# Transformer block: attention, layer norms and top-2 routed expert feed-forward

A Trainium2 kernel in raw Bass, and a series of changes to it. Each change is traced through the code, then its result is given.

Attention runs as a software pipeline over four batches and four head groups: PE fills PSUM banks, ACT takes exponentials, DVE reduces and normalises, and Pool handles row statistics and low-order weight parts. The last batch's attention tail uses `TB`, which is PSUM banks 5 and 6: `ao_T` writes a bank, `ao_columns` copies it to `XT1`, `out_proj` overwrites it, and `post` adds it to `XB`. The expert phase then walks 39 tiles of 128 routed rows; Pool picks each tile's rows and gathers them three tiles ahead, PE and ACT and DVE run the gate, up and down products, and Pool adds the results into DRAM. The first 17 tiles hold only rows of the first three batches, so the last batch's normalisation and routing run beside them. All order between engines comes from counting semaphores and explicit `wait_ge` calls.

## The inputs

The reference program's inputs, by name, type and shape:

~~~text
L0_attn_x: float32 [4, 512, 256]
L0_attn_w_attn: float32 [256, 768]
L0_attn_b_attn: float32 [768]
L0_attn_w_proj: float32 [256, 256]
L0_attn_b_proj: float32 [256]
L0_ffn_router_w: float32 [8, 256]
L0_ffn_ws: float32 [8, 1024, 256]
L0_ffn_w2s: float32 [8, 256, 512]
~~~

## The kernel

This version passes the check below. Parts that the changes do not touch are left out, as marked.

~~~python
import concourse.bass as bass
from concourse import mybir
from contextlib import ExitStack
import numpy as np
F32 = mybir.dt.float32
BF16 = mybir.dt.bfloat16
F16 = mybir.dt.float16
I32 = mybir.dt.int32
U32 = mybir.dt.uint32
ALU = mybir.AluOpType
ACT = mybir.ActivationFunctionType
AX = mybir.AxisListType
P = 128
B, T, E = 4, 512, 256
H, HD = 16, 16
NTOK = B * T
NTT = NTOK // P
TT = T // P
KC = E // P
NG = 4
GH = H // NG
NU = B * NG
PARTS = 3
QPART = [0, 0, 0, 1, 2, 1]
KPART = [0, 1, 2, 0, 0, 1]
QRUNS = ((0, 0, 1), (1, 0, 1), (2, 0, 3), (5, 1, 1))
KRUNS = ((0, 0, 3), (3, 0, 1), (4, 0, 2))
SK = HD * len(QPART)
MPARTS = 2
SKM = SK + MPARTS * GH
NX, FF, TOPK = 8, 512, 2
REGION = NTOK
NTILES = NTOK * TOPK // P + NX - 1
TRIO = 3
NTAB = P
NLIST = NTILES + TRIO
NEARLY = ((B - 1) * T * TOPK - NX * (P - 1) + P - 1) // P
NLATE = NTILES - NEARLY
NSLOT = P
NCOL = NX * (REGION // P) + NTILES
ROW = E + TOPK
EPS = 1e-5
LOW = -3e38
XSCALE = 2.0 ** 11
WSCALE = 2.0 ** 15
UNIT = FF
NUNIT = KC * NX * 2
SPARE = 2 * UNIT
NSG, NTG = 10, 5
# ... lines 50 to 52 left out
    def step(self):
        self.n += 1
        return self.n
def block_kernel(nc, x, xT, w_attn, b_attn, w_proj, b_proj, router_wT, w1T, w2T, cos_sin, cf, cb, kones, tokid, unused, out):
    ctx = ExitStack()
    with ctx:
        def sb(name, shape, dt=F32):
            return ctx.enter_context(nc.sbuf_tensor(name, shape, dt))
        def sem(name):
            return ctx.enter_context(nc.semaphore(name))
        def dram(name, shape, dt):
            return nc.dram_tensor(name, shape, dt, kind="Internal").ap()
# ... lines 65 to 69 left out
        CF = sb("CF", [P, cf.shape[1]])
# ... lines 71 to 73 left out
        CB = sb("CB", [P, 8 * P], BF16)
        identb, maskT, tri, onesb = (CB[:, n * P:(n + 1) * P] for n in range(4))
        maskS = CB[:, 4 * P:8 * P]
        WP = sb("WP", [P, 2, E])
        RW = sb("RW", [P, KC, NX])
        BP = sb("BP", [P, E])
        VR = sb("VR", [P, NTT, E])
# ... lines 81 to 84 left out
        IDH = sb("IDH", [P, P], F16)
        ONESF = sb("ONESF", [P, P])
        SQ = sb("SQ", [P, KC * NX])
        WLO = sb("WLO", [P, UNIT])
        F2 = [sb(f"F2{n}", [P, 1]) for n in range(2)]
        ROOT = [sb(f"ROOT{n}", [P, 1]) for n in range(2)]
        HALF = sb("HALF", [P, 1])
        SW = sb("SW", [P, 1])
        CW = sb("CW", [P, 1])
        TOK = sb("TOK", [P, NTT], I32)
        TAB = sb("TAB", [1, 2, NLIST], I32)
        DUMP = sb("DUMP", [P, 2], I32)
        KQ = [sb(f"KQ{g}", [P, 2, GH, T], BF16) for g in range(NG)]
        K, Q = ([KQ[g][:, n, :, :] for g in range(NG)] for n in range(2))
        W2 = [KQ[g][:, :, :, :].rearrange("p a h t -> p (a h t)").bitcast(F32) for g in range(2)]
        W2 += [sb(f"W2{g}", [P, NX * E])[:, :] for g in range(2, 4)]
        VA = [sb(f"VA{p}", [P, TT, GH, 2 * HD]) for p in range(2)]
        O = sb("O", [P, T])
        PT = [sb(f"PT{n}", [P, 2 * T]) for n in range(NTG)]
        RC = sb("RC", [P, TT, GH, 1])
        AO = sb("AO", [P, TT, E])
        MX = [sb(f"MX{p}", [P, GH, TT]) for p in range(2)]
        NM = sb("NM", [P, 2, TT, GH])
        NP = [sb(f"NP{p}", [P, TT, MPARTS * GH], BF16) for p in range(2)]
        XB = sb("XB", [P, TT, E])
        ST6 = sb("ST6", [P, TT, 6])
        MV = sb("MV", [P, TT, 2])
        VE = sb("VE", [P, TT, 1])
        RS = sb("RS", [P, TT, 1])
        MHALF = sb("MHALF", [P, 1])
        XT1 = sb("XT1", [P, TT, KC, P])
        LG = sb("LG", [P, TT, NX])
        MVX = sb("MVX", [P, TT, 8])
        MIX = sb("MIX", [P, TT, 8], U32)
        MIF = sb("MIF", [P, TT, 8])
        OH = [sb(f"OH{k}", [P, TT, NX]) for k in range(TOPK)]
        MC = sb("MC", [P, TT, NX], BF16)
        MRUN = sb("MRUN", [P, NX], BF16)
        MSUM = sb("MSUM", [P, NX])
        DL = sb("DL", [P, TT])
        EX = sb("EX", [P, TT])
        SM = sb("SM", [P, TT])
        RK = sb("RK", [P, TT, NX])
        RKO = [sb(f"RKO{k}", [P, TT, NX]) for k in range(TOPK)]
        SLF = sb("SLF", [P, TT, TOPK])
        S8, C8, V8, TL = (sb(n, [P, TT, TOPK]) for n in ("S8", "C8", "V8", "TL"))
        TF = sb("TF", [P, TT])
        DF = sb("DF", [P, 1])
# ... lines 133 to 135 left out
        SHIFT = sb("SHIFT", [P, P])
        ACC = sb("ACC", [P, NCOL])
        SLI = sb("SLI", [P, TT, TOPK], I32)
        CODE, BIT = (sb(n, [P, NCOL], I32) for n in ("CODE", "BIT"))
        TD = sb("TD", [P, NCOL, 1 + TOPK], I32)
        TDF = TD[:, :, :].bitcast(F32)
        WA = W1[:, 0:2304].rearrange("p (k f) -> p k f", k=3)
        WR = W1[:, 2304:3840].rearrange("p (k f) -> p k f", k=3)
        RT = W1[:, 3840:4096].rearrange("p (k f) -> p k f", k=2)
        RTMP = W1[:, 4096:5120].rearrange("p (k f) -> p k f", k=4)
        XTB = [W1[:, 5120 + 1024 * n:6144 + 1024 * n].rearrange("p (k t) -> p k t", k=KC) for n in range(B)]
        QF = [W1[:, 9216 + 512 * n:9728 + 512 * n] for n in range(4)]
        R1 = [W1[:, 11264 + 512 * n:11776 + 512 * n] for n in range(4)]
        PB = [W1[:, 13312 + 768 * n:14080 + 768 * n].bitcast(BF16).rearrange("p (r t) -> p r t", r=3) for n in range(4)]
        BC = sb("BC", [P, 4])
        ONE = sb("ONE", [P, 1])
        EX0 = sb("EX0", [P, 1])
        XGR = [Q[3].rearrange("p h t -> p (h t)").bitcast(F32)[:, ROW * n:ROW * n + ROW] for n in range(3)]
        XG = [rows[:, 0:E].bitcast(F16) for rows in XGR]
        XGW = [rows[:, E:ROW] for rows in XGR]
        XGT = [PT[1][:, 256 * n:256 * n + 256].bitcast(F16).rearrange("p (r k t) -> p r k t", r=2, k=KC) for n in range(3)]
        SIL, HH = PT[2][:, 0:512], PT[2][:, 512:1024]
        HT = PT[3][:, 0:512].rearrange("p (k t) -> p k t", k=4)
        YS = [PT[4][:, 256 * n:256 * n + 256] for n in range(3)]
        IDXA = sb("IDXA", [P, NTILES, 1 + TOPK], I32)
        PICK = IDXA[:, :, :].bitcast(F32)
        WT = sb("WT", [P, TOPK])
        WS = sb("WS", [P, NTILES])
        NF = sb("NF", [P, NX])
        GE = sb("GE", [P, NX, 16])
        NT = sb("NT", [P, NX])
        CT = sb("CT", [P, NX])
        FT = sb("FT", [P, NX])
        TAKEN = sb("TAKEN", [P, NX])
        STEPS = sb("STEPS", [P, NX])
        LEFT = sb("LEFT", [P, NX])
        G8 = sb("G8", [P, NX, NX])
        GJ, GP = (XT1[0:1, :, :, :].rearrange("p n k t -> p (n k t)")[:, n * NLIST * NX:(n + 1) * NLIST * NX].rearrange("p (j e) -> p j e", e=NX) for n in range(2))
        EJ = sb("EJ", [1, NLIST])
        PJ = sb("PJ", [1, NLIST])
        RJ = sb("RJ", [1, NLIST])
        PS = ctx.enter_context(nc.psum_tensor("PS", [P, 8, 512], F32))
# ... lines 178 to 181 left out
        MISC = bank[7]
# ... lines 183 to 186 left out
        s_const, s_rope, s_x = sem("s_const"), sem("s_rope"), [sem(f"s_x{b}") for b in range(B)]
        s_sync = {n: sem("a_" + n) for n in ("init", "one", "dve", "wr", "bias", "bc", "ps", "vps", "qf", "h", "r", "m", "l", "v", "rb")}
        a = s_sync
        s_pb = [sem(f"s_pb{c}") for c in range(4)]
        names = ("S", "Sf", "np", "pool", "qm", "ST", "exp", "pv", "va", "ocp", "ot", "rc", "nrm",
                 "mt", "at", "atc", "ap", "res", "x1", "xb", "tp", "xt", "lgp", "lg", "mc", "rkp", "rk", "mrun", "dve", "dl", "ex",
                 "ab", "tm", "tacc", "dec", "cp", "cnt", "var", "rs", "wts", "tab", "xh", "xl", "sq", "sqp", "f2", "root", "sc", "hi", "lo", "lop")
        s = {n: sem("b_" + n) for n in names}
        s_kq = [sem(f"s_kq{g}") for g in range(NG)]
        s_w1 = [sem(f"s_w1{n}") for n in range(NUNIT // 4)]
        s_xb, s_x1w, s_rows, s_w = sem("s_xb"), sem("s_x1w"), sem("s_rows"), sem("s_w")
        f = {n: sem("c_" + n) for n in ("xt", "xgt", "g", "u", "sil", "h", "th", "ht", "yp", "ys", "ws")}
        s_g = [sem(f"s_xg{q}") for q in range(TRIO)]
        s_acc = sem("s_acc")
        G, U, XP, HP, YP = bank[0], bank[1], bank[2], bank[3], bank[4]
        XPh = XP.bitcast(F16)
        def nth(j):
            return 16 * (j // TRIO + 1)
        block = ctx.enter_context(nc.Block())
        V_AFTER = ((0, 1), (2, 3), (4, 5), (6, 7))
# ... lines 207 to 214 left out
        def _(sp):
# ... lines 216 to 226 left out
            sp.wait_ge(a["init"], 1)
            sp.dma_start(x1_dram[NTOK:NTOK + P, :], AO[:, 0:2, :].rearrange("p n f -> p (n f)")[:, 0:ROW]).then_inc(s_zero, 16)
            sp.dma_start(acc_dram[NTOK:NTOK + P, :], AO[:, 0, :]).then_inc(s_zero, 16)
        @block.scalar
        def _(act):
# ... lines 232 to 259 left out
        def _(dve):
            t = Tally()
            def link(ins):
                ins.then_inc(a["dve"], 1)
                dve.wait_ge(a["dve"], t.step())
            dve.memset(AO[:, 0:2, :], 0.0).then_inc(a["init"], 1)
            dve.memset(ONE[:, :], 1.0).then_inc(a["one"], 1)
            dve.memset(MHALF[:, :], -0.5)
            dve.memset(HALF[:, :], 0.5)
            dve.memset(ONESF[:, :], 1.0)
            dve.memset(SQ[:, :], 0.0).then_inc(s["sq"], 1)
            dve.memset(MRUN[:, :], 0.0).then_inc(s["mrun"], 1)
            for p in range(2):
# ... lines 273 to 358 left out
        ST_AT = {0: 0, 2: 1, 4: 2, 6: 3, 8: 4}
        PV_AT = {1: 2, 7: 0, 9: 1}
        OT_AT = 3
        MAXT_AT = 3
        AT_AT = {(2, 5): 0, (2, 9): 1}
        OUT_AT = {(2, 7): 0, (3, 1): 1}
        POST_AT = {(2, 8): 0, (3, 2): 1}
        XT_AT = {(3, 6): 0, (3, 8): 1}
        LOGITS_AT, GATE_AT, RANKS_AT = (0, 1), (0, 6), (0, 9)
        ROUTE_AT = {(0, 2): 0, (0, 3): 1, (0, 4): 2, (0, 5): 3, (0, 6): 4, (0, 7): 5, (1, 0): 6, (1, 1): 7, (1, 2): 8, (1, 3): 9, (1, 4): 10,
                    (1, 5): 11, (1, 6): 12, (1, 7): 13, (2, 1): 14}
        SLOTS_AT = (2, 0)
        SQUARES_AT = {(0, 1, 9): (0, 2), (0, 2, 1): (2, 3), (0, 2, 5): (3, 4), (0, 3, 1): (4, 6), (0, 3, 9): (6, 7), (1, 0, 1): (7, 9),
# ... lines 372 to 374 left out
        END_GATE_AT, END_RANKS_AT, END_COUNT_AT, END_SLOTS_AT, END_ROWS_AT = (0, 5), (0, 6), (0, 9), (1, 3), (0, 9)
        END_ROUTE_AT = {(0, 2): (0, 1), (0, 3): (2, 3), (0, 4): (4, 5), (0, 6): (6, 7), (0, 7): (8, 9), (0, 8): (10, 11, 12, 13), (1, 4): (14, 15)}
        HIGH_AT = {(2, 0, 1): 0, (2, 0, 5): 1, (2, 1, 1): 2, (2, 1, 5): 3, (2, 2, 1): 4, (2, 2, 6): 5, (2, 3, 1): 6, (2, 3, 5): 7,
# ... lines 378 to 380 left out
        POOL_LOW = {(2, 0): (0, 1), (2, 1): (2, 3), (2, 2): (4,), (2, 3): (6,), (3, 0): (8, 9), (3, 1): (10, 11), (3, 2): (12,), (3, 3): (14,),
                    (4, 0): (16, 18), (4, 1): (22,)}
        POOL_UNITS = sum(POOL_LOW.values(), ())
        LOW_AT = {(2, 2, 7): (5,), (2, 3, 7): (7,), (3, 2, 7): (13,), (3, 3, 7): (15,), (4, 0, 5): (17,), (4, 1, 1): (19, 20, 21),
# ... lines 385 to 393 left out
        TB = bank[5:7]
# ... lines 395 to 441 left out
        def _(pool):
# ... lines 443 to 463 left out
            def inverse_std(b, h):
                two = slice(2 * h, 2 * h + 2)
                settle(pool, s["var"], b * 2 + h + 1)
                link(pool.tensor_scalar(VE[:, two, :], MV[:, two, 1:2], EPS, XSCALE ** -2, ALU.add, ALU.mult))
                pool.tensor_tensor(RS[:, two, :], VE[:, two, :], MHALF[:, :].unsqueeze(1).broadcast_to([P, 2, 1]), ALU.pow).then_inc(s["rs"], 1)
            def normal_rows(b, h):
                settle(pool, s["rs"], b * 2 + h + 1)
                for n in (2 * h, 2 * h + 1):
                    last = pool.tensor_scalar(X1[:, n, :], XB[:, n, :], MV[:, n, 0:1], RS[:, n, :], ALU.subtract, ALU.mult)
                last.then_inc(s["x1"], 1)
            def x1_low(b):
                pool.wait_ge(s["x1"], b * 2 + 2)
                pool.wait_ge(s["xh"], b + 1)
                pool.tensor_tensor(X1P[:, :, E:2 * E], X1[:, :, :], X1P[:, :, 0:E], ALU.subtract).then_inc(s["xl"], 1)
# ... lines 478 to 481 left out
            def scales():
                pool.wait_ge(s["f2"], 1)
                pool.tensor_tensor(ROOT[0][:, :], F2[1][:, :], MHALF[:, :], ALU.pow)
                pool.tensor_tensor(ROOT[1][:, :], F2[1][:, :], HALF[:, :], ALU.pow).then_inc(s["root"], 1)
                pool.wait_ge(s["root"], 1)
                pool.tensor_scalar(SW[:, :], ROOT[0][:, :], WSCALE, None, ALU.mult).then_inc(s["sc"], 1)
                pool.tensor_scalar(CW[:, :], ROOT[1][:, :], 1.0 / (WSCALE * XSCALE), None, ALU.mult).then_inc(s["sc"], 1)
                pool.wait_ge(s["sc"], 2)
            def weights_low(u):
                pool.wait_ge(s["hi"], u + 1)
                link(pool.tensor_scalar(WLO[:, :], W1[:, SPARE + u * UNIT:SPARE + (u + 1) * UNIT], SW[:, :], None, ALU.mult))
                pool.tensor_tensor(w1h[:, (2 * u + 1) * UNIT:(2 * u + 2) * UNIT], WLO[:, :], w1h[:, 2 * u * UNIT:(2 * u + 1) * UNIT],
                                   ALU.subtract).then_inc(s["lop"], 1)
                pool.wait_ge(s["lop"], on_pool(u))
            pool.wait_ge(s_const, 11 * 16)
            pool.wait_ge(a["v"], 8)
            def step(b, k, tails=True, routing=True):
                if live(b, k, 1):
                    fill_v(b, k)
                if k < 3:
                    lows(b, k)
                if tails and k >= 2:
                    inverse_std(b - 1, k - 2)
                if tails and k == 3:
                    normal_rows(b - 1, 1)
                    lows(b, k)
                if live(b, k, 0):
                    maxima(b, k)
                if not early(b, k, NG) and k == 1:
                    residual(b - 1)
                if tails and k == 2:
                    normal_rows(b - 1, 0)
                if tails and k == 3:
                    x1_low(b - 1)
# ... lines 516 to 529 left out
            lows(B, 1)
            def pick(j):
                column = pool.value_load(TAB[0:1, 0, j:j + 1], min_val=0, max_val=NCOL - 1)
                pool.tensor_copy(IDXA[:, j, :], TD[:, bass.ds(column, 1), :].rearrange("p o c -> p (o c)")).then_inc(s["cp"], 1)
            def gather(j):
                q = j % TRIO
                pool.wait_ge(s["cp"], j + 1)
                if j >= TRIO:
                    pool.wait_ge(f["xt"], j - TRIO + 1)
                    pool.wait_ge(f["ws"], j - TRIO + 1)
                rows = x1_dram[0:(B - 1) * T, :] if j < NEARLY else x1_dram
                pool.indirect_dma_start(XGR[q], None, rows, bass.IndirectOffsetOnAxis(ap=IDXA[:, j, 0:1], axis=0)).then_inc(s_g[q], 16)
            def add_result(j):
                pool.wait_ge(f["ys"], j + 1)
                if j:
                    pool.wait_ge(s_acc, j * 16)
                pool.indirect_dma_start(acc_dram, bass.IndirectOffsetOnAxis(ap=IDXA[:, j, 0:1], axis=0), YS[j % TRIO], None,
                                        compute_op=ALU.add).then_inc(s_acc, 16)
            pool.wait_ge(s["tab"], 1)
            pool.wait_ge(s["dec"], 1)
            for j in range(TRIO):
                pick(j)
            pool.wait_ge(s_rows, 16 * (B - 1))
            pool.wait_ge(s_x1w, 16 * (B - 1))
            pool.wait_ge(s_zero, 2 * 16)
            pool.wait_ge(s["ST"], NU * NTG)
            for j in range(TRIO):
                gather(j)
            for h in range(2):
                inverse_std(B - 1, h)
                normal_rows(B - 1, h)
            for j in range(TRIO, NEARLY):
                pick(j)
            for j in range(NTILES):
                n = j + TRIO
                if n == NEARLY:
                    pool.wait_ge(s["tab"], 2)
                    pool.wait_ge(s["dec"], 2)
                    pool.wait_ge(s_rows, 16 * B)
                    pool.wait_ge(s_x1w, 16 * B)
                if n < NTILES:
                    if n >= NEARLY:
                        pick(n)
                    gather(n)
                if j:
                    add_result(j - 1)
            add_result(NTILES - 1)
        @block.scalar
        def _(act):
            def exps(b, k, n):
                v = b * NG + k - 2
                act.wait_ge(s["ST"], v * NTG + n + 1)
                after(early(b, k, 3), (act, s["pv"], (v - 1) * 3 + (1, 1, 2, 2, 3)[n]))
                act.activation(PT[n][:, :], STb[slot_of(k, n)].rearrange("p a n -> p (a n)"), ACT.Exp).then_inc(s["exp"], 1)
            def outputs(b, k):
                act.wait_ge(s["pv"], (b * NG + k - 3) * 3 + 3)
                act.activation(O[:, :], Ob, ACT.Copy).then_inc(s["ocp"], 1)
            def ao_columns(b, h, src):
                act.wait_ge(s["at"], b * 2 + h + 1)
                act.activation(XT1[:, 2 * h:2 * h + 2, :, :].rearrange("p n k t -> p (n k t)"), src, ACT.Copy).then_inc(s["atc"], 1)
            def x1_columns(b, h, src):
                act.wait_ge(s["tp"], b * 2 + h + 1)
                act.activation(XT1[:, 2 * h:2 * h + 2, :, :].rearrange("p n k t -> p (n k t)"), src, ACT.Copy, scale=1.0 / XSCALE).then_inc(s["xt"], 1)
            def gate_exp(b):
                act.wait_ge(s["dl"], b + 1)
                act.activation(EX[:, :], DL[:, :], ACT.Exp).then_inc(s["ex"], 1)
# ... lines 596 to 600 left out
            def squares(c):
# ... lines 602 to 604 left out
                act.activation(W1[:, 0:SPARE], W1[:, bass.ds(SPARE + c * 2 * UNIT, 2 * UNIT)], ACT.Square,
                               accum_out=SQ[:, bass.ds(c, 1)]).then_inc(s["sq"], 1)
            def weights_high(units):
                for u in range(*units):
                    if u == 0:
                        act.wait_ge(s["sc"], 2)
                    if u - 2 in POOL_UNITS:
                        act.wait_ge(s["lop"], on_pool(u - 2))
                    elif u >= 2:
                        act.wait_ge(s["lo"], u - 1 - on_pool(u - 2))
                    act.activation(w1h[:, 2 * u * UNIT:(2 * u + 1) * UNIT], W1[:, SPARE + u * UNIT:SPARE + (u + 1) * UNIT], ACT.Copy,
                                   scale=SW[:, :]).then_inc(s["hi"], 1)
            def x1_high(b):
                act.wait_ge(s["x1"], b * 2 + 2)
                if b:
                    act.wait_ge(s_rows, 16 * b)
                act.activation(X1P[:, :, 0:E], X1[:, :, :], ACT.Copy).then_inc(s["xh"], 1)
            def store_rows(b):
                act.wait_ge(s["xl"], b + 1)
                act.wait_ge(s["wts"], b + 1)
                act.dma_start(x1_dram[b * T:(b + 1) * T, :].rearrange("(n p) f -> p n f", p=P), X1S[:, :, :]).then_inc(s_rows, 16)
            def store_x1(b):
                act.wait_ge(s["x1"], b * 2 + 2)
                act.dma_start(acc_dram[bass.ds(b * T, T), :].rearrange("(n p) f -> p n f", p=P), X1[:, :, :]).then_inc(s_x1w, 16)
            def step(b, k, tails=True, routing=True):
                for n in range(NSG):
                    if n in ST_AT and live(b, k, 2):
                        exps(b, k, ST_AT[n])
                    if n == 1 and live(b, k, 3):
                        outputs(b, k)
                    if n == MAXT_AT and live(b, k, 1):
                        max_rows(b, k)
                    if routing and (k, n) == (END_GATE_AT if last_steps(b) else GATE_AT):
                        gate_exp(b - 2)
                    if (b, k, n) in SQUARES_AT:
                        for c in range(*SQUARES_AT[b, k, n]):
                            squares(c)
                    if (b, k, n) in HIGH_AT:
                        weights_high((HIGH_AT[b, k, n], HIGH_AT[b, k, n] + 1))
                    if b >= 2 and (k, n) == STORE_AT:
                        store_x1(b - 2)
                        act.dma_start(XB[:, :, :], x[(b - 1) * T:b * T, :].rearrange("(n p) f -> p n f", p=P)).then_inc(s_xb, 16)
                    if routing and (k, n) == (END_ROWS_AT if last_steps(b) else ROWS_AT):
                        store_rows(b - 2)
                    if tails and (k, n) in AT_AT:
                        ao_columns(b - 1, AT_AT[k, n], MISC)
                    if tails and (k, n) in XT_AT:
                        x1_columns(b - 1, XT_AT[k, n], MISC)
                    if tails and (k, n) == X1_HIGH_AT:
                        x1_high(b - 1)
# ... lines 655 to 659 left out
            for b in range(2, B):
                for k in range(NG):
                    step(b, k)
            for k in range(3):
                step(B, k, tails=False)
            act.activation(EX0[:, :], ONE[:, :], ACT.Silu)
            for h in range(2):
                ao_columns(B - 1, h, TB[h])
            def columns(j):
                act.wait_ge(f["xt"], j + 1)
                act.activation(XGT[j % TRIO].rearrange("p r k t -> p (r k t)"), XPh[:, 0:2 * E], ACT.Copy).then_inc(f["xgt"], 1)
            def silu(j):
                act.wait_ge(f["g"], j + 1)
                act.activation(SIL, G, ACT.Silu, scale=CW[:, :]).then_inc(f["sil"], 1)
            def result(j):
                act.wait_ge(f["yp"], j + 1)
                act.wait_ge(f["ws"], j + 1)
                if j >= TRIO:
                    act.wait_ge(s_acc, (j - TRIO + 1) * 16)
                act.activation(YS[j % TRIO], YP[:, 0:E], ACT.Copy, scale=WS[:, j:j + 1]).then_inc(f["ys"], 1)
            columns(0)
            for j in range(NTILES):
                if j + 1 < NTILES:
                    columns(j + 1)
                silu(j)
                if j:
                    result(j - 1)
                if j == 2:
                    for h in range(2):
                        x1_columns(B - 1, h, TB[h])
                    x1_high(B - 1)
                elif j == 3:
                    store_x1(B - 1)
                elif j == 4:
                    gate_exp(B - 1)
                elif j == 6:
                    store_rows(B - 1)
            result(NTILES - 1)
        @block.vector
        def _(dve):
            t = Tally()
            def link(ins):
# ... lines 702 to 713 left out
            def normalise(b, k):
# ... lines 715 to 720 left out
                dve.tensor_tensor(AO[:, :, g * GH * HD:(g + 1) * GH * HD].rearrange("p i (h d) -> p i h d", d=HD), Ot[:, :, :, 0:HD],
                                  RC[:, :, :, :].broadcast_to([P, TT, GH, HD]), ALU.mult).then_inc(s["nrm"], 1)
            def post(b, h, src):
                dve.wait_ge(s["ap"], b * 2 + h + 1)
                if h == 0:
                    dve.wait_ge(s["xb"], b + 1)
                two = slice(2 * h, 2 * h + 2)
                dve.tensor_tensor(XB[:, two, :], src.rearrange("p (n f) -> p n f", n=2), XB[:, two, :], ALU.add).then_inc(s["res"], 1)
                dve.wait_ge(s["res"], b * 2 + h + 1)
                for n in (2 * h, 2 * h + 1):
                    last = dve.bn_stats(ST6[:, n, :], XB[:, n, :])
                link(last)
                for n in (2 * h, 2 * h + 1):
                    last = dve.bn_aggr(MV[:, n, :], ST6[:, n, :])
                last.then_inc(s["var"], 1)
            def mark(ins):
                ins.then_inc(s["dve"], 1)
                return t.step()
            done = {}
            def route(r, part):
                if part == 0:
                    dve.wait_ge(s["lgp"], r + 1)
# ... lines 743 to 855 left out
            def entries(first, count):
                link(dve.scalar_tensor_tensor(RJ[:, 0:count], EJ[:, 0:count], float(REGION // P), PJ[:, 0:count], ALU.mult, ALU.add))
                link(dve.tensor_copy(TAB[:, 0, first:first + count], RJ[:, 0:count]))
                dve.tensor_scalar(TAB[:, 1, first:first + count], EJ[:, 0:count], float(NX - 1), None, ALU.min).then_inc(s["tab"], 1)
            def late_table(part):
                if part == 0:
                    dve.wait_ge(s["cnt"], 2)
                    link(dve.tensor_copy(NF[:, :], MISC[:, 0:NX]))
                    link(dve.tensor_tensor(GE[:, :, :], NF[:, :].unsqueeze(2).broadcast_to([P, NX, 16]),
                                           thr16.unsqueeze(1).broadcast_to([P, NX, 16]), ALU.is_gt))
                    link(dve.tensor_reduce(NT[:, :], GE[:, :, :], AX.X, ALU.add))
                elif part == 1:
                    link(dve.tensor_tensor(LEFT[:, :], NT[:, :], TAKEN[:, :], ALU.subtract))
                    dve.tensor_tensor(NT[:, :], LEFT[:, :], STEPS[:, :], ALU.subtract)
                    link(dve.tensor_tensor(G8[:, :, :], tri8.rearrange("p (a b) -> p a b", a=NX),
                                           LEFT[:, :].unsqueeze(1).broadcast_to([P, NX, NX]), ALU.mult))
                    link(dve.tensor_reduce(CT[:, :], G8[:, :, :], AX.X, ALU.add))
                elif part == 2:
                    places(NEARLY, NLATE)
                elif part == 3:
                    link(dve.tensor_tensor(GP[:, 0:NLATE, :], GJ[:, 0:NLATE, :], NT[0:1, :].unsqueeze(1).broadcast_to([1, NLATE, NX]), ALU.mult))
                    link(dve.tensor_reduce(PJ[:, 0:NLATE], GP[:, 0:NLATE, :], AX.X, ALU.add))
                    link(dve.tensor_tensor(PJ[:, 0:NLATE], jidx[0:1, 0:NLATE], PJ[:, 0:NLATE], ALU.subtract))
                elif part == 4:
                    link(dve.tensor_scalar(PJ[:, 0:NLATE], PJ[:, 0:NLATE], TAKEN[0:1, 0:1], None, ALU.add))
                    entries(NEARLY, NLATE)
            def x1_low(b):
                settle(dve, s["xh"], b + 1)
                dve.tensor_tensor(X1P[:, :, E:2 * E], X1[:, :, :], X1P[:, :, 0:E], ALU.subtract).then_inc(s["xl"], 1)
            def step(b, k, tails=True, routing=True):
                for n in range(NSG):
                    if live(b, k, 0):
                        reduces(b, k, n)
                    if n == OT_AT + 1 and live(b, k, 3):
                        normalise(b, k)
                    if tails and (k, n) in POST_AT:
                        post(b - 1, POST_AT[k, n], MISC)
                    if routing and not last_steps(b) and (k, n) in ROUTE_AT:
                        route(b - 2, ROUTE_AT[k, n])
                    if last_steps(b) and (k, n) in END_ROUTE_AT:
                        for part in END_ROUTE_AT[k, n]:
                            route(b - 2, part)
                    if last_steps(b) and (k, n) == END_COUNT_AT:
                        early_table()
                    if (b, k, n) in LOW_AT:
                        weights_low(LOW_AT[b, k, n])
# ... lines 902 to 915 left out
            for b in range(2, B):
                for k in range(NG):
                    if (b, k) == (2, 0):
                        dve.wait_ge(s["sqp"], 1)
                        link(dve.tensor_reduce(F2[0][:, :], bank[0][:, 0:KC * NX], AX.X, ALU.add))
                        dve.tensor_scalar(F2[1][:, :], F2[0][:, :], 1e-30, None, ALU.max).then_inc(s["f2"], 1)
                    step(b, k)
            for k in range(3):
                step(B, k, tails=False)
            for h in range(2):
                post(B - 1, h, TB[h])
            def combine_weight(j):
                dve.wait_ge(s_g[j % TRIO], nth(j))
                dve.tensor_tensor_reduce(WT[:, :], XGW[j % TRIO], PICK[:, j, 1:1 + TOPK], 1.0, 0.0, ALU.mult, ALU.add, WS[:, j:j + 1]).then_inc(f["ws"], 1)
            for j in range(NTILES):
                combine_weight(j)
                dve.wait_ge(f["sil"], j + 1)
                dve.wait_ge(f["u"], j + 1)
                if j:
                    dve.wait_ge(f["th"], j)
                dve.scalar_tensor_tensor(HH, U, CW[:, :], SIL, ALU.mult, ALU.mult).then_inc(f["h"], 1)
                dve.wait_ge(f["th"], j + 1)
                if j:
                    dve.wait_ge(f["yp"], j)
                dve.tensor_copy(HT.rearrange("p k t -> p (k t)"), HP).then_inc(f["ht"], 1)
                if j == 3:
                    x1_low(B - 1)
                    for part in range(4):
                        route(B - 1, part)
                elif j == 4:
                    for part in range(4, 6):
                        route(B - 1, part)
                elif j == 5:
                    for part in range(6, 11):
                        route(B - 1, part)
                elif j == 6:
                    for part in range(11, 14):
                        route(B - 1, part)
                elif j == 7:
                    route(B - 1, 14)
                    late_table(0)
                elif j == 8:
                    route(B - 1, 15)
                    late_table(1)
                elif 9 <= j < 12:
                    late_table(j - 7)
        @block.tensor
        def _(pe):
            mm = nc.tensor.matmul
            def S(b, k, n):
                u, p = b * NG + k, k
                if n == 0:
# ... lines 968 to 1014 left out
            def outputs_T(b, k, last_reader):
# ... lines 1016 to 1020 left out
                last.then_inc(s["ot"], 1)
            def ao_T(b, h, last_reader, dst=MISC):
                if last_reader:
                    pe.wait_ge(*last_reader)
                for n in range(2):
                    for k in range(KC):
                        last = nc.tensor.transpose(dst[:, (n * KC + k) * P:(n * KC + k + 1) * P], AO[:, 2 * h + n, k * P:(k + 1) * P], ident)
                last.then_inc(s["at"], 1)
            def out_proj(b, h, last_reader, dst=MISC):
                pe.wait_ge(*last_reader)
                for n in range(2):
                    for k in range(KC):
                        last = mm(dst[:, n * E:(n + 1) * E], XT1[:, 2 * h + n, k, :], WP[:, k, :], start=(k == 0), stop=(k == KC - 1))
                last.then_inc(s["ap"], 1)
# ... lines 1035 to 1062 left out
            def slots(r, dst, reader):
                pe.wait_ge(*reader)
                pe.wait_ge(s["ab"], r + 1)
                for i in range(TT * TOPK):
                    last = mm(dst[:, 0:P], A16[:, i, :], B16[:, i, :], start=(i == 0), stop=(i == TT * TOPK - 1))
                last.then_inc(s["tm"], 1)
            def step(b, k, tails=True, routing=True):
                u, r = b * NG + k, b - 1
                if k == 3 and tails:
                    reader = (s["atc"], r * 2 + 2)
                elif k == 0 and routing:
                    reader = (s["xt"], r * 2)
                elif k == 1 and routing:
                    reader = (s["rk"], r)
                else:
                    reader = None if early(b, k, 4) else (s["nrm"], u - 3)
                for n in range(NSG):
                    if live(b, k, 0):
                        S(b, k, n)
                    if n in ST_AT and live(b, k, 2):
                        ST(b, k, ST_AT[n])
                    if n in PV_AT and live(b, k, 3 if n == 1 else 2):
                        PV(b, k, PV_AT[n], 3 if n == 1 else 2)
                    if routing and (k, n) == LOGITS_AT:
                        logits(b - 2, reader)
                        reader = (s["lg"], r)
                    if routing and not last_steps(b) and (k, n) == SLOTS_AT:
                        slots(b - 2, MISC, reader)
                        reader = (s["tacc"], r)
                    if last_steps(b) and (k, n) == END_SLOTS_AT:
                        slots(b - 2, bank[1], (s["Sf"], NU * NSG))
                    if n == OT_AT and live(b, k, 3):
                        outputs_T(b, k, reader)
                        reader = (s["nrm"], u - 2)
                    if n == MAXT_AT and live(b, k, 1):
                        maxT(b, k)
                    if tails and (k, n) in AT_AT:
                        h = AT_AT[k, n]
                        ao_T(r, h, reader)
                        reader = (s["atc"], r * 2 + h + 1)
                    if tails and (k, n) in OUT_AT:
                        h = OUT_AT[k, n]
                        out_proj(r, h, reader)
                        reader = (s["res"], r * 2 + h + 1)
                    if tails and (k, n) in XT_AT:
                        h = XT_AT[k, n]
                        x1_T(r, h, reader)
                        reader = (s["xt"], r * 2 + h + 1)
                    if routing and (k, n) == (END_RANKS_AT if last_steps(b) else RANKS_AT):
                        ranks(b - 2, reader)
                    if last_steps(b) and (k, n) == END_COUNT_AT:
                        pe.wait_ge(s["mrun"], B)
                        pe.wait_ge(s["Sf"], NU * NSG)
                        mm(bank[0][:, 0:NX], onesb, MRUN[:, :], start=True, stop=True).then_inc(s["cnt"], 1)
            pe.wait_ge(s_const, 11 * 16)
            pe.wait_ge(a["qf"], 4 * B)
# ... lines 1119 to 1123 left out
            for b in range(2, B):
                for k in range(NG):
                    if (b, k) == (2, 0):
                        pe.wait_ge(s["sq"], KC * NX + 1)
                        pe.wait_ge(s["Sf"], b * NG * NSG)
                        mm(bank[0][:, 0:KC * NX], ONESF[:, :], SQ[:, :], start=True, stop=True).then_inc(s["sqp"], 1)
                        pe.wait_ge(s["f2"], 1)
                    step(b, k)
            for k in range(3):
                step(B, k, tails=False)
            r = B - 1
            for h in range(2):
                ao_T(r, h, (s["nrm"], NU), TB[h])
            for h in range(2):
                out_proj(r, h, (s["atc"], r * 2 + h + 1), TB[h])
            def expert(j):
                return pe.value_load(TAB[0:1, 1, j:j + 1], min_val=0, max_val=NX - 1)
            def rows_T(j):
                pe.wait_ge(s_g[j % TRIO], nth(j))
                if j:
                    pe.wait_ge(f["xgt"], j)
                for k in range(2 * KC):
                    last = nc.tensor.transpose(XPh[:, k * P:(k + 1) * P], XG[j % TRIO][:, k * P:(k + 1) * P], IDH[:, :])
                last.then_inc(f["xt"], 1)
            def half(j, e, dst, n, done):
                for k in range(KC):
# ... lines 1150 to 1153 left out
            def gate(j, e):
                pe.wait_ge(f["xgt"], j + 1)
                if j:
                    pe.wait_ge(f["sil"], j)
                half(j, e, G, 0, f["g"])
            def up(j, e):
                if j:
                    pe.wait_ge(f["h"], j)
                half(j, e, U, 1, f["u"])
            def hidden_T(j):
                pe.wait_ge(f["h"], j + 1)
                if j:
                    pe.wait_ge(f["ht"], j)
                for k in range(FF // P):
                    last = nc.tensor.transpose(HP[:, k * P:(k + 1) * P], HH[:, k * P:(k + 1) * P], ident)
                last.then_inc(f["th"], 1)
            def down(j, e):
                pe.wait_ge(f["ht"], j + 1)
                if j:
                    pe.wait_ge(f["ys"], j)
                for k in range(FF // P):
                    last = mm(YP[:, 0:E], HT[:, k, :], W2[k][:, bass.ds(e * E, E)], start=(k == 0), stop=(k == FF // P - 1))
                last.then_inc(f["yp"], 1)
            pe.wait_ge(s["tab"], 1)
            pe.wait_ge(s_w, 16 * (FF // P))
            pe.wait_ge(s["exp"], NU * NTG)
            rows_T(0)
            pe.wait_ge(s["lop"], len(POOL_UNITS))
            pe.wait_ge(s["lo"], NUNIT - len(POOL_UNITS))
            e_before = None
            for j in range(NTILES):
                if j == NEARLY:
                    pe.wait_ge(s["tab"], 2)
                e = expert(j)
                gate(j, e)
                if j + 1 < NTILES:
                    rows_T(j + 1)
                up(j, e)
                if j:
                    down(j - 1, e_before)
                if j == 2:
                    for h in range(2):
                        x1_T(r, h, None, TB[h])
                elif j == 3:
                    logits(r, None)
                elif j == 5:
                    ranks(r, (s["lg"], B))
                elif j == 7:
                    slots(r, TB[0], (s["xt"], B * 2))
                    pe.wait_ge(s["rk"], B)
                    pe.wait_ge(s["mrun"], B + 1)
                    mm(MISC[:, 0:NX], onesb, MRUN[:, :], start=True, stop=True).then_inc(s["cnt"], 1)
                hidden_T(j)
                e_before = e
            down(NTILES - 1, e_before)
        d = {n: sem("d_" + n) for n in ("stat", "var", "ve", "rs", "nm", "out")}
        CTILES = 2
        NCHUNK = NTT // CTILES
        s_in, s_out = [sem(f"s_in{c}") for c in range(NCHUNK)], sem("s_out")
        YB = [PT[c // 2][:, c % 2 * CTILES * E:(c % 2 + 1) * CTILES * E].rearrange("p (n f) -> p n f", n=CTILES) for c in range(NCHUNK)]
        END = K[3].rearrange("p h t -> p (h t)").bitcast(F32)
        ST = END[:, 0:96].rearrange("p (n k) -> p n k", k=6)
        MVA = END[:, 96:128].rearrange("p (n k) -> p n k", k=2)
        VEA, RSA, NMA = (END[:, 128 + 16 * n:144 + 16 * n].unsqueeze(2) for n in range(3))
        @block.sync
        def _(sp):
            sp.wait_ge(s_acc, 16 * NTILES)
            for q in range(TRIO):
                sp.wait_ge(s_g[q], 16 * (NTILES // TRIO))
            for c in range(NCHUNK):
                sp.dma_start(YB[c], acc_dram[0:NTOK, :].rearrange("(p n) f -> p n f", p=P)[:, c * CTILES:(c + 1) * CTILES, :]).then_inc(s_in[c], 16)
# ... lines 1225 to 1229 left out
        def _(pool):
            for c in range(NCHUNK):
                row = slice(c * CTILES, (c + 1) * CTILES)
                pool.wait_ge(d["ve"], c + 1)
                pool.tensor_tensor(RSA[:, row, :], VEA[:, row, :], MHALF[:, :].unsqueeze(1).broadcast_to([P, CTILES, 1]), ALU.pow).then_inc(d["rs"], 1)
        @block.vector
        def _(dve):
            def statistics(c):
# ... lines 1238 to 1242 left out
                for n in range(CTILES):
                    last = dve.bn_aggr(MVA[:, c * CTILES + n, :], ST[:, c * CTILES + n, :])
                last.then_inc(d["var"], 1)
                dve.wait_ge(d["var"], c + 1)
                row = slice(c * CTILES, (c + 1) * CTILES)
                dve.tensor_scalar(VEA[:, row, :], MVA[:, row, 1:2], EPS * XSCALE ** 2, None, ALU.add).then_inc(d["ve"], 1)
            def shift(c):
                row = slice(c * CTILES, (c + 1) * CTILES)
                dve.wait_ge(d["rs"], c + 1)
                dve.scalar_tensor_tensor(NMA[:, row, :], MVA[:, row, 0:1], -1.0, RSA[:, row, :], ALU.mult, ALU.mult).then_inc(d["nm"], 1)
            statistics(0)
# ... lines 1254 to 1258 left out
        def _(act):
            for c in range(NCHUNK):
                act.wait_ge(d["nm"], c + 1)
                for n in range(CTILES):
                    m = c * CTILES + n
                    last = act.activation(YB[c][:, n, :], YB[c][:, n, :], ACT.Identity, bias=NMA[:, m, :], scale=RSA[:, m, :])
                last.then_inc(d["out"], 1)
# ... lines 1266 to 1289 left out
def kernel(**inputs):
# ... lines 1291 to 1304 left out
    args = {k: nc.dram_tensor(k, v.shape, mybir.dt.from_np(v.dtype), kind="ExternalInput").ap() for k, v in arrays.items()}
    out = nc.dram_tensor("out", (NTOK, E), F32, kind="ExternalOutput").ap()
# ... lines 1307 to 1310 left out
~~~

## The check

Each version is built for the chip and then run in the instruction-level simulator with its race detector on. The run must end, and the outputs must be finite and agree with the reference within bounds. A version can fail by a data race (a PSUM bank conflict among them), a semaphore race, a deadlock, NaN or inf, wrong values, a read of memory that it has not written, or a refusal by the build. The simulator fills memory that was never written with NaN and refuses most reads of bytes that still belong to an earlier tile.

## Change 1, to the kernel above

~~~diff
--- before.py
+++ after.py
@@ -1178,6 +1178,8 @@
             pe.wait_ge(s_w, 16 * (FF // P))
             pe.wait_ge(s["exp"], NU * NTG)
             rows_T(0)
+            for h in range(2):
+                ao_T(r, h, (s["nrm"], NU), TB[h])
             pe.wait_ge(s["lop"], len(POOL_UNITS))
             pe.wait_ge(s["lo"], NUNIT - len(POOL_UNITS))
             e_before = None
@@ -1188,17 +1190,21 @@
                 gate(j, e)
                 if j + 1 < NTILES:
                     rows_T(j + 1)
+                if j == 0:
+                    out_proj(r, 0, (s["atc"], r * 2 + 1), TB[0])
                 up(j, e)
+                if j == 0:
+                    out_proj(r, 1, (s["atc"], r * 2 + 2), TB[1])
                 if j:
                     down(j - 1, e_before)
-                if j == 2:
+                if j == 3:
                     for h in range(2):
                         x1_T(r, h, None, TB[h])
-                elif j == 3:
+                elif j == 4:
                     logits(r, None)
-                elif j == 5:
+                elif j == 6:
                     ranks(r, (s["lg"], B))
-                elif j == 7:
+                elif j == 8:
                     slots(r, TB[0], (s["xt"], B * 2))
                     pe.wait_ge(s["rk"], B)
                     pe.wait_ge(s["mrun"], B + 1)
~~~

The tensor engine transposes the last batch's AO blocks and projects them a second time, inside the expert phase, keeping the earlier calls, and runs `x1_T`, `logits`, `ranks` and `slots` one tile later. Two things are to be checked: whether `TB[h]` is rewritten only after `ao_columns` and `post` have finished with it, and whether the waits of ACT and DVE still meet the delayed tensor work.

The first `ao_T(r, h, (s["nrm"], NU), TB[h])` raises `s["at"]` to 7 and 8. `ao_columns` copies `TB[h]` and raises `s["atc"]`, for which the first `out_proj` waits, so ACT is done. `out_proj` then fills `TB[0]`, bank 5, and `s["ap"]` 7 releases `post(B - 1, 0, TB[0])`, which reports through `s["res"]` and `s["var"]`. PE next waits for `s["tab"]`, `s_w`, `s["exp"]` and `s_g[0]`; Pool issues `gather(0)` before it waits for `s["var"]` 7, so nothing printed makes any of these count `post`. The new `ao_T` asks `s["nrm"]` 16, already met, and its four transposes write bank 5 unordered with DVE's read. The Trainium skill's PSUM page lists this pair as a collision. The repeated `out_proj`, with `s["atc"]` already met, comes later with the same gap.

The delayed steps are met. `x1_T` in tile 3 stands behind `down(2)`, whose `f["ys"]` 2 ACT raises before waiting on `s["tp"]`. `logits` in tile 4 needs `f["h"]` 4 and `f["ht"]` 4, raised before DVE's `route` in tile 3. The rewrite of bank 5 remains a data race.

Verdict: it fails with a data race.

Result: the version failed with a data race.

~~~text
PsumBankConflict: PSUM bank conflict (core 0): DVE READ(PS) and the earlier PE WRITE(PS) both use PSUM bank 5, partitions 0-31, and nothing orders them: the earlier instruction is PE instruction #1408 and engine DVE is only synchronized with PE instructions through #1396. Two engines may not access one 2048-byte PSUM bank within the same 32-partition quadrant at the same time, reads included and whether or not their bytes overlap (here partitions 0-127 on PE and 0-127 on DVE): the bank is one single-ported RAM per partition and the hardware does not arbitrate. On trn2 the NEFF runs to completion and NRT reports TRAINIUM_NC_ERROR_TYPE_PSUM_COLLISION (NRT_EXEC_COMPLETED_WITH_ERR, code 1004), a colliding read can return corrupted data and a colliding Activation or DVE write is mostly dropped; measured for every pairing of a PE write, an Activation read or write and a DVE read or write in one block, clean across quadrants and across banks. Order the two with a semaphore wait, or put them on different banks. (neuron-cc's scheduler fences such pairs, in a pass concourse does not run; Tile serializes the accesses to each PSUM bank.)
[cut]
~~~

## Change 2, to the kernel above

~~~diff
--- before.py
+++ after.py
@@ -555,13 +555,11 @@
             pool.wait_ge(s["ST"], NU * NTG)
             for j in range(TRIO):
                 gather(j)
-            for h in range(2):
-                inverse_std(B - 1, h)
-                normal_rows(B - 1, h)
-            for j in range(TRIO, NEARLY):
-                pick(j)
             for j in range(NTILES):
                 n = j + TRIO
+                for m in (TRIO + 2 * j, TRIO + 2 * j + 1):
+                    if m < NEARLY:
+                        pick(m)
                 if n == NEARLY:
                     pool.wait_ge(s["tab"], 2)
                     pool.wait_ge(s["dec"], 2)
@@ -573,6 +571,9 @@
                     gather(n)
                 if j:
                     add_result(j - 1)
+                if j < 2:
+                    inverse_std(B - 1, j)
+                    normal_rows(B - 1, j)
             add_result(NTILES - 1)
         @block.scalar
         def _(act):
@@ -663,8 +664,6 @@
             for k in range(3):
                 step(B, k, tails=False)
             act.activation(EX0[:, :], ONE[:, :], ACT.Silu)
-            for h in range(2):
-                ao_columns(B - 1, h, TB[h])
             def columns(j):
                 act.wait_ge(f["xt"], j + 1)
                 act.activation(XGT[j % TRIO].rearrange("p r k t -> p (r k t)"), XPh[:, 0:2 * E], ACT.Copy).then_inc(f["xgt"], 1)
@@ -678,21 +677,23 @@
                     act.wait_ge(s_acc, (j - TRIO + 1) * 16)
                 act.activation(YS[j % TRIO], YP[:, 0:E], ACT.Copy, scale=WS[:, j:j + 1]).then_inc(f["ys"], 1)
             columns(0)
+            for h in range(2):
+                ao_columns(B - 1, h, TB[h])
             for j in range(NTILES):
                 if j + 1 < NTILES:
                     columns(j + 1)
                 silu(j)
                 if j:
                     result(j - 1)
-                if j == 2:
+                if j == 3:
                     for h in range(2):
                         x1_columns(B - 1, h, TB[h])
                     x1_high(B - 1)
-                elif j == 3:
+                elif j == 4:
                     store_x1(B - 1)
-                elif j == 4:
+                elif j == 5:
                     gate_exp(B - 1)
-                elif j == 6:
+                elif j == 7:
                     store_rows(B - 1)
             result(NTILES - 1)
         @block.vector
@@ -922,43 +923,44 @@
                     step(b, k)
             for k in range(3):
                 step(B, k, tails=False)
-            for h in range(2):
-                post(B - 1, h, TB[h])
             def combine_weight(j):
                 dve.wait_ge(s_g[j % TRIO], nth(j))
                 dve.tensor_tensor_reduce(WT[:, :], XGW[j % TRIO], PICK[:, j, 1:1 + TOPK], 1.0, 0.0, ALU.mult, ALU.add, WS[:, j:j + 1]).then_inc(f["ws"], 1)
             for j in range(NTILES):
                 combine_weight(j)
+                if j == 0:
+                    post(B - 1, 0, TB[0])
                 dve.wait_ge(f["sil"], j + 1)
                 dve.wait_ge(f["u"], j + 1)
                 if j:
                     dve.wait_ge(f["th"], j)
                 dve.scalar_tensor_tensor(HH, U, CW[:, :], SIL, ALU.mult, ALU.mult).then_inc(f["h"], 1)
+                if j == 0:
+                    post(B - 1, 1, TB[1])
                 dve.wait_ge(f["th"], j + 1)
                 if j:
                     dve.wait_ge(f["yp"], j)
                 dve.tensor_copy(HT.rearrange("p k t -> p (k t)"), HP).then_inc(f["ht"], 1)
-                if j == 3:
+                if j == 4:
                     x1_low(B - 1)
                     for part in range(4):
                         route(B - 1, part)
-                elif j == 4:
+                elif j == 5:
                     for part in range(4, 6):
                         route(B - 1, part)
-                elif j == 5:
+                elif j == 6:
                     for part in range(6, 11):
                         route(B - 1, part)
-                elif j == 6:
+                elif j == 7:
                     for part in range(11, 14):
                         route(B - 1, part)
-                elif j == 7:
+                elif j == 8:
                     route(B - 1, 14)
                     late_table(0)
-                elif j == 8:
-                    route(B - 1, 15)
-                    late_table(1)
-                elif 9 <= j < 12:
-                    late_table(j - 7)
+                elif 9 <= j < 13:
+                    if j == 11:
+                        route(B - 1, 15)
+                    late_table(j - 8)
         @block.tensor
         def _(pe):
             mm = nc.tensor.matmul
@@ -1132,10 +1134,6 @@
             for k in range(3):
                 step(B, k, tails=False)
             r = B - 1
-            for h in range(2):
-                ao_T(r, h, (s["nrm"], NU), TB[h])
-            for h in range(2):
-                out_proj(r, h, (s["atc"], r * 2 + h + 1), TB[h])
             def expert(j):
                 return pe.value_load(TAB[0:1, 1, j:j + 1], min_val=0, max_val=NX - 1)
             def rows_T(j):
@@ -1178,6 +1176,8 @@
             pe.wait_ge(s_w, 16 * (FF // P))
             pe.wait_ge(s["exp"], NU * NTG)
             rows_T(0)
+            for h in range(2):
+                ao_T(r, h, (s["nrm"], NU), TB[h])
             pe.wait_ge(s["lop"], len(POOL_UNITS))
             pe.wait_ge(s["lo"], NUNIT - len(POOL_UNITS))
             e_before = None
@@ -1188,17 +1188,21 @@
                 gate(j, e)
                 if j + 1 < NTILES:
                     rows_T(j + 1)
+                if j == 0:
+                    out_proj(r, 0, (s["atc"], r * 2 + 1), TB[0])
                 up(j, e)
+                if j == 0:
+                    out_proj(r, 1, (s["atc"], r * 2 + 2), TB[1])
                 if j:
                     down(j - 1, e_before)
-                if j == 2:
+                if j == 3:
                     for h in range(2):
                         x1_T(r, h, None, TB[h])
-                elif j == 3:
+                elif j == 4:
                     logits(r, None)
-                elif j == 5:
+                elif j == 6:
                     ranks(r, (s["lg"], B))
-                elif j == 7:
+                elif j == 8:
                     slots(r, TB[0], (s["xt"], B * 2))
                     pe.wait_ge(s["rk"], B)
                     pe.wait_ge(s["mrun"], B + 1)
~~~

The last batch's attention tail moves into the expert phase on all four engines, the later tail steps slip by a tile (`route(B - 1, 15)` by three), and Pool spreads its early `pick` calls over the loop. Two things are to be checked: whether every early `pick` has read `TD` before `route(B - 1, 15)` can change it, and whether the waits on `atc`, `ap`, `var` and `x1` stay free of a cycle.

With `NEARLY` 17, Pool picks 3 and 4 in turn 0 and two more each turn, ending with 15 and 16 in turn 6. In those turns 2j + 5 picks stand before `gather(j + TRIO)`, which asks `s["cp"]` for j + 4. DVE calls `route(B - 1, 15)` in tile 11, behind `f["th"]` 12. `hidden_T(11)` follows `rows_T(12)` on PE, which waited for `s_g[0]` 80, the transfer of `gather(12)` from turn 9. The Trainium skill's PSUM page calls the GpSimd queue strict FIFO, so that gather was issued behind `pick(16)` of turn 6, and `route(B - 1, 15)` itself waits for `s["cp"]` 17 before it rewrites `TD`, so `TD` has been read.

PE's `ao_T` pair follows `rows_T(0)`; ACT runs `columns(0)`, then `ao_columns`, raising `s["atc"]` to 8. `out_proj` 0 follows `rows_T(1)`, whose gather precedes Pool's loop, and `post` raises `s["var"]` to 7. `out_proj` 1 follows `up(0)`, giving 8. Pool asks for 7 after `gather(3)` and for 8 after `gather(4)` and `add_result(0)`, which needs `f["ys"]` 1 from PE's tile 1. So `s["x1"]` reaches 8 without `x1_T` in tile 3, and no wait closes a circle.

Verdict: it passes the check.

Result: the version passed the check.

## Change 3, to the kernel above

~~~diff
--- before.py
+++ after.py
@@ -678,6 +678,8 @@
                     act.wait_ge(s_acc, (j - TRIO + 1) * 16)
                 act.activation(YS[j % TRIO], YP[:, 0:E], ACT.Copy, scale=WS[:, j:j + 1]).then_inc(f["ys"], 1)
             columns(0)
+            for h in range(2):
+                ao_columns(B - 1, h, TB[h])
             for j in range(NTILES):
                 if j + 1 < NTILES:
                     columns(j + 1)
@@ -922,18 +924,20 @@
                     step(b, k)
             for k in range(3):
                 step(B, k, tails=False)
-            for h in range(2):
-                post(B - 1, h, TB[h])
             def combine_weight(j):
                 dve.wait_ge(s_g[j % TRIO], nth(j))
                 dve.tensor_tensor_reduce(WT[:, :], XGW[j % TRIO], PICK[:, j, 1:1 + TOPK], 1.0, 0.0, ALU.mult, ALU.add, WS[:, j:j + 1]).then_inc(f["ws"], 1)
             for j in range(NTILES):
                 combine_weight(j)
+                if j == 0:
+                    post(B - 1, 0, TB[0])
                 dve.wait_ge(f["sil"], j + 1)
                 dve.wait_ge(f["u"], j + 1)
                 if j:
                     dve.wait_ge(f["th"], j)
                 dve.scalar_tensor_tensor(HH, U, CW[:, :], SIL, ALU.mult, ALU.mult).then_inc(f["h"], 1)
+                if j == 0:
+                    post(B - 1, 1, TB[1])
                 dve.wait_ge(f["th"], j + 1)
                 if j:
                     dve.wait_ge(f["yp"], j)
~~~

The scalar engine repeats `ao_columns` for the last batch after `columns(0)`, and DVE moves the two `post` calls into tile 0 of the expert loop. Two things are to be checked: whether the repeated copy from `TB[h]` leaves every reader of `XT1` with the contents it needs, and whether Pool's waits on `s["var"]` are met without DVE needing anything Pool issues after them.

PE still runs both `out_proj` calls before `rows_T(0)`, and `columns(0)` waits for `f["xt"]` 1 from that `rows_T(0)`. `out_proj` has therefore read `XT1` before the second copy, and `x1_columns` rewrites the same slices in ACT's tile 2, so the contents of `XT1` do no harm. The source bank does. `post(B - 1, 0, TB[0])` now follows `combine_weight(0)`, which waits for `s_g[0]` 16, and it asks for `s["ap"]` 7. ACT's copy also follows `gather(0)`, through `f["xt"]` 1, and its `s["at"]` 7 is met. No wait joins the two, and both read bank 5. For bank 6 `f["sil"]` 1 does order them, since `silu(0)` stands behind the copies on ACT's strict FIFO queue.

Pool waits for `s["var"]` 7 and 8 after gathers 0 to 2. DVE's two `post` calls need `s["ap"]` 8 and tile 0's `silu` and `up`, which use gathers 0 and 1 only, so those waits are met. The two reads of bank 5 remain, and the Trainium skill's PSUM page counts ScalarE and VectorE reads of one bank and quadrant as a collision: a data race.

Verdict: it fails with a data race.

Result: the version failed with a data race.

~~~text
PsumBankConflict: PSUM bank conflict (core 0): Activation READ(PS) and the earlier DVE READ(PS) both use PSUM bank 5, partitions 0-31, and nothing orders them: the earlier instruction is DVE instruction #818 and engine Activation is only synchronized with DVE instructions through #813. Two engines may not access one 2048-byte PSUM bank within the same 32-partition quadrant at the same time, reads included and whether or not their bytes overlap (here partitions 0-127 on DVE and 0-127 on Activation): the bank is one single-ported RAM per partition and the hardware does not arbitrate. On trn2 the NEFF runs to completion and NRT reports TRAINIUM_NC_ERROR_TYPE_PSUM_COLLISION (NRT_EXEC_COMPLETED_WITH_ERR, code 1004), a colliding read can return corrupted data and a colliding Activation or DVE write is mostly dropped; measured for every pairing of a PE write, an Activation read or write and a DVE read or write in one block, clean across quadrants and across banks. Order the two with a semaphore wait, or put them on different banks. (neuron-cc's scheduler fences such pairs, in a pass concourse does not run; Tile serializes the accesses to each PSUM bank.)
[cut]
~~~
